# A change to a kernel

A Trainium2 kernel in Tile for eight cores. Each change is traced through the code before it is run; then its result is given, and at the end why.

## The inputs

From the reference program:

~~~python
kernel_name = 'mk_adaln_d1_jaxref_r8_61d2ea'
~~~

The reference program's inputs, by name, type and shape, before any split over the cores:

~~~text
L0_attn_x: bfloat16 [4, 512, 128]
L0_attn_Wd_q_w: bfloat16 [128, 64]
L0_attn_Wd_q_b: bfloat16 [64]
L0_attn_Wu_q_w: bfloat16 [64, 128]
L0_attn_Wu_q_b: bfloat16 [128]
L0_attn_Wq_r_w: bfloat16 [64, 128]
L0_attn_Wq_r_b: bfloat16 [128]
L0_attn_Wk_r_w: bfloat16 [128, 128]
L0_attn_Wk_r_b: bfloat16 [128]
L0_attn_Wd_kv_w: bfloat16 [128, 64]
L0_attn_Wd_kv_b: bfloat16 [64]
L0_attn_Wu_k_w: bfloat16 [64, 128]
L0_attn_Wu_k_b: bfloat16 [128]
L0_attn_Wu_v_w: bfloat16 [64, 128]
L0_attn_Wu_v_b: bfloat16 [128]
L0_attn_Wo_w: bfloat16 [128, 128]
L0_attn_Wo_b: bfloat16 [128]
L0_ffn_Wg: bfloat16 [128, 8]
L0_ffn_W1: bfloat16 [8, 128, 512]
L0_ffn_b1: bfloat16 [8, 512]
L0_ffn_W2: bfloat16 [8, 512, 128]
L0_ffn_b2: bfloat16 [8, 128]
L0_c: bfloat16 [4, 128]
L0_wmod: bfloat16 [128, 768]
~~~

## The kernel

This version passes the check below.

~~~python
from contextlib import ExitStack
import numpy as np
import concourse.bass as bass
from concourse import mybir
from concourse.libnrt import PhysicalAddress, get_dma_mask_from_physical, logical_to_physical_core_id
F32, BF, F16, I32 = mybir.dt.float32, mybir.dt.bfloat16, mybir.dt.float16, mybir.dt.int32
ALU = mybir.AluOpType
ACT = mybir.ActivationFunctionType
AX = mybir.AxisListType
GROUP = [list(range(8))]
D, S, NQ, H, HD, E, FF = 128, 512, 256, 16, 8, 8, 512
TOPK = 512
NT = 64
SLACK = 0.125
SAFE = 80.0
BIAS_MM = {1, 2}
FOLDED = (4, 5, 6, 7)
WARM1, WARM2 = 10, 0
def input_shard_spec():
    return {"L0_attn_x": (("core_a", "core_b"), None, None), "L0_c": (("core_a", "core_b"), None)}
def _consts():
    import ml_dtypes
    p = np.arange(128)
    hb = (p[:, None] // 8 == p[None, :] // 8).astype(float)
    oz = np.zeros((128, 4, 32))
    for r in range(4):
        oz[:, r, 8 * r : 8 * r + 8] = 1
    drop = np.eye(128) - (p[:, None] == 127)
    c16 = np.concatenate([hb, oz.reshape(128, 128), drop], 1).astype(np.float16)
    rmask = ((p[:, None] // 8) % 4 == np.arange(4)[None]).astype(np.float32)
    hmask = (p[:, None] // 8 == np.arange(16)[None]).astype(np.float32)
    c32 = np.concatenate([rmask, hmask], 1).astype(np.float32)
    pos = np.arange(S, dtype=np.float32)
    ang = pos * np.float32(1.0 / 64)
    cs, sn = np.cos(ang), np.sin(ang)
    rope = np.stack([cs - 1, cs - 1, -sn, sn])
    rope = rope.astype(np.float32)
    rope = np.ascontiguousarray(rope.reshape(4, 2, 128, 2).transpose(0, 1, 3, 2)).reshape(4, S)
    sel = np.zeros((4, 32))
    sel[0, 0] = sel[1, 1] = sel[2, 0] = sel[3, 1] = 1
    iota = np.repeat(np.arange(1, NT + 1)[:, None], 8, 1).reshape(1, -1)
    iota = np.broadcast_to(iota, (128, NT * 8)).astype(ml_dtypes.bfloat16)
    return c16, c32, rope, sel.astype(np.float16), iota
def kernel(tc, ins, outs):
    nc = tc.nc
    pe, act, dve, pool, sp = nc.tensor, nc.scalar, nc.vector, nc.gpsimd, nc.sync
    A = {k[len("L0_") :]: v for k, v in ins.items()}
    out = outs[0]
    c16_h, c32_h, rope_h, sel_h, iota_h = _consts()
    c16_d = nc.inline_tensor(c16_h, name="k_c16")
    c32_d = nc.inline_tensor(c32_h, name="k_c32")
    rope_d = nc.inline_tensor(rope_h, name="k_rope")
    sel_d = nc.inline_tensor(sel_h, name="k_sel")
    iota_d = nc.inline_tensor(iota_h, name="k_iota")
    row = lambda ap: ap[:].rearrange("(o n) -> o n", o=1)
    with ExitStack() as es:
        sb = es.enter_context(tc.sbuf_pool(name="sb", bufs=1))
        def T(shape, dt, name):
            return sb.tile(shape, dt, name=name)
        region = ExitStack()
        region.enter_context(tc.manual_schedule())
        col = lambda ap: ap[:].rearrange("(n o) -> n o", o=1)
        xt = T([128, 4, 128], BF, "xt")
        sp.dma_start(out=xt[:].rearrange("p (h n) d -> p h n d", h=2), in_=A["attn_x"][0].rearrange("(h p n) d -> p h n d", p=128, n=2))
        act.preload_act_table_set("natural_log_exp_and_others")
        wmod = T([128, 768], BF, "wmod")
        act.dma_start(out=wmod[:], in_=A["wmod"][:, :])
        wq2 = T([64, 2, 128], BF, "wq2")
        act.dma_start(out=wq2[:, 1, :], in_=A["attn_Wu_q_w"][:, :])
        ident = T([128, 128], F16, "ident")
        pool.memset(ident[:], 0.0)
        pool.affine_select(out=ident[:], in_=ident[:], pattern=[[-1, 128]], compare_op=ALU.not_equal, fill=1.0, base=0, channel_multiplier=1)
        b1w = T([128, 3, FF], BF, "b1w")
        ccol = T([128, 1], BF, "ccol")
        bdc = T([128, 1], BF, "bdc")
        bcol = T([128, 4], BF, "bcol")
        with nc.allow_non_contiguous_dma(reason="single columns"):
            pool.dma_start(out=ccol[:], in_=A["c"][:, :].rearrange("o d -> d o"))
            pool.dma_start(out=bdc[0:64, :], in_=col(A["attn_Wd_q_b"]))
            for i, k in enumerate(("Wq_r_b", "Wu_q_b", "Wu_v_b", "Wk_r_b")):
                pool.dma_start(out=bcol[:, i : i + 1], in_=col(A["attn_" + k]))
                if i == 1:
                    pool.dma_start(out=bdc[64:128, :], in_=col(A["attn_Wd_kv_b"]))
        b1x = T([128, E - FOLDED[0], FF], BF, "b1x")
        last = T([1, 128], F16, "last")
        ones16 = T([128, 128], F16, "ones16")
        dve.memset(ones16[:], 1.0)
        eps = T([128, 1], F32, "eps")
        dve.memset(eps[:], 1e-5)
        onesb = T([128, 256], BF, "onesb")
        dve.memset(onesb[:], 1.0)
        brw = T([128, 3, 128], BF, "brw")
        dve.memset(brw[:, 0, :], 1.0078125 / TOPK / NT)
        dve.memset(brw[:, 1, :], -1.359375 / 2048 / NT)
        dve.memset(brw[:, 2, :], 1.359375 / 2048)
        dve.memset(b1x[:], 0.0)
        wd = T([128, 128], BF, "wd")
        sp.dma_start(out=wd[:, 0:64], in_=A["attn_Wd_q_w"][:, :])
        sp.dma_start(out=wd[:, 64:128], in_=A["attn_Wd_kv_w"][:, :])
        wkv = T([128, 2, 128], BF, "wkv")
        sp.dma_start(out=wkv[64:128, 0, :], in_=A["attn_Wu_k_w"][:, :])
        wkr = T([128, 128], BF, "wkr")
        sp.dma_start(out=wkr[:], in_=A["attn_Wk_r_w"][:, :])
        sp.dma_start(out=wq2[:, 0, :], in_=A["attn_Wq_r_w"][:, :])
        sp.dma_start(out=wkv[64:128, 1, :], in_=A["attn_Wu_v_w"][:, :])
        c32 = T([128, 20], F32, "c32")
        sp.dma_start(out=c32[:], in_=c32_d[:, :])
        rmask, hmask = c32[:, 0:4], c32[:, 4:20]
        c16 = T([128, 384], F16, "c16")
        sp.dma_start(out=c16[:], in_=c16_d[:, :])
        hb, oz, drop = c16[:, 0:128], c16[:, 128:256], c16[:, 256:384]
        rope = T([4, S], F32, "rope")
        sp.dma_start(out=rope[:], in_=rope_d[:, :])
        sel = T([4, 32], F16, "sel")
        sp.dma_start(out=sel[:], in_=sel_d[:, :])
        wo = T([128, 128], BF, "wo")
        sp.dma_start(out=wo[:], in_=A["attn_Wo_w"][:, :])
        bo = T([1, 128], BF, "bo")
        sp.dma_start(out=bo[:], in_=row(A["attn_Wo_b"]))
        w1 = T([128, E, FF], BF, "w1")
        w2 = T([128, E, 4, 128], BF, "w2")
        b1e = T([1, FF], BF, "b1e")
        sp.dma_start(out=b1e[:], in_=A["ffn_b1"][E - 1 : E, :])
        sp.dma_start(out=b1x[127:128], in_=A["ffn_b1"][FOLDED[0] :, :].rearrange("(o e) f -> o e f", o=1))
        b1r = T([32, 128], BF, "b1r")
        sp.dma_start(out=b1r[:], in_=A["ffn_b1"][:, :].rearrange("e (c f) -> (e c) f", f=128))
        for i in range(2):
            e = slice(4 * i, 4 * i + 4)
            sp.dma_start(out=w1[:, e, :], in_=A["ffn_W1"][e].rearrange("e d f -> d e f"))
        for i in range(2):
            e = slice(4 * i, 4 * i + 4)
            sp.dma_start(out=w2[:, e], in_=A["ffn_W2"][e].rearrange("e (c p) h -> p e c h", p=128))
        wg = T([128, E], BF, "wg")
        sp.dma_start(out=wg[:], in_=A["ffn_Wg"][:, :])
        b2 = T([E, 128], BF, "b2")
        sp.dma_start(out=b2[:], in_=A["ffn_b2"][:, :])
        iota = T([128, NT, 8], BF, "iota")
        sp.dma_start(out=iota[:].rearrange("p a b -> p (a b)"), in_=iota_d[:, :])
        pid_pool = nc.gpsimd.partition_id()
        off_pool = nc.gpsimd.snap((pid_pool % 2) * NQ)
        nhalf_pool = nc.gpsimd.snap((pid_pool % 2) * 2)
        xof = T([128, 2, 128], F32, "xof")
        hr = T([128, NQ], F16, "hr")
        w1x = T([128, E, FF], F16, "w1x")
        mx1 = T([128, 128], F16, "mx1")
        vz = T([128, 4, H, 32], F16, "vz")
        KT = T([128, S], F16, "KT")
        QM = T([128, 4, NQ], F16, "QM")
        KT0 = T([32, S], F16, "KT0")
        QM0 = T([32, NQ], F16, "QM0")
        modc = T([128, 4], F32, "modc")
        gab = T([128, 2, 128], F16, "gab")
        wog = T([128, 128], F16, "wog")
        bog = T([1, 128], F16, "bog")
        b2g = T([128, 128], F16, "b2g")
        w2g = T([128, E, 4, 128], F16, "w2g")
        b1c = T([128, 32], F32, "b1c")
        flag = T([1, 1], I32, "flag")
        attnT = T([128, NQ], F16, "attnT")
        MM = dict(skip_group_check=True)
        bq = T([128, 1], F32, "bq")
        gr = T([128, 256], F32, "gr")
        bvc = T([128, 1], F16, "bvc")
        zbs = T([128, 1], F16, "zbs")
        sa16 = T([128, 1], F16, "sa16")
        zk = T([128, 4], F16, "zk")
        z4 = T([128, 4], F16, "z4")
        ropeq = T([4, NQ], F32, "ropeq")
        scc = T([128, 128], F16, "scc")
        hT = T([128, S], F16, "hT")
        wkc = T([128, 128], F16, "wkc")
        wqc = T([128, 132], F16, "wqc")
        wvc = T([128, 128], F16, "wvc")
        sq = T([128, S + NQ], BF, "sq")
        og = T([128, 8, 256], BF, "og")
        qf = T([128, NQ], F16, "qf")
        attn = ExitStack()
        pA = attn.enter_context(tc.psum_pool(name="pA", bufs=1))
        nd = pA.tile([128, 512], F32, name="nd")
        aux = pA.tile([128, 512], F32, name="aux")
        num, den = nd[:, 0:NQ], nd[:, NQ : 2 * NQ]
        pools = {}
        ppool = attn.enter_context(tc.sbuf_pool(name="pp", bufs=5))
        SC = lambda g: (pools["p1"] if g % 2 else pA).tile([128, 1536], F32, name="sc")
        units = [(4 * j + r, half) for r in (1, 2, 3, 0) for half in range(2) for j in (1, 2, 3, 0)]
        groups = [units[i : i + 3] for i in range(0, len(units), 3)]
        first = set()
        def scores(g, fill=512):
            us, sc = groups[g], SC(g)
            if fill:
                pe.matmul(sc[:, 0:fill], lhsT=ident[:], rhs=hT[:, 0:fill], start=True, stop=True, **MM)
            for t in range(2):
                for i, (h, half) in enumerate(us):
                    j, r = h // 4, h % 4
                    kt = 2 * half + t
                    kk, qq = (KT[32 * j : 32 * j + 32], QM[32 * j : 32 * j + 32, r, :]) if h else (KT0, QM0[:])
                    pe.matmul(sc[:, 512 * i + 256 * t : 512 * i + 256 * t + 256], lhsT=kk[:, 128 * kt : 128 * kt + 128], rhs=qq, start=True, stop=True, tile_position=(32 * j, 0), **MM)
            return sc
        pts, pss = {}, {}
        def exps(g, sc):
            w = 512 * len(groups[g])
            pt = ppool.tile([128, 1536], BF, name="pt")
            act.activation(pt[:, 0:w], sc[:, 0:w], ACT.Exp, scale=1.0 / 12)
            pts[g] = pt
        def sums(g):
            n = len(groups[g])
            ps = ppool.tile([128, 3, NQ], BF, name="ps")
            pv = pts[g][:, 0 : 512 * n].rearrange("p (i t q) -> p i t q", i=n, t=2)
            dve.tensor_tensor(ps[:, 0:n, :], pv[:, :, 0, :], pv[:, :, 1, :], ALU.add)
            pss[g] = ps
        def values(b, part):
            for k, which in (((0, 0), (1, 0)), ((0, 1),))[part]:
                for u in range(4 * b, 4 * b + 4):
                    (h, half), (g, i) = units[u], divmod(u, 3)
                    j, r = h // 4, h % 4
                    kt = 2 * half + k
                    st_ = j not in first
                    first.add(j)
                    lhsT, rhs, dst = (vz[:, kt, h, :], pts[g][:, 512 * i + 256 * k : 512 * i + 256 * k + 256], num) if which == 0 else (oz[:, 32 * r : 32 * r + 32], pss[g][:, i, :], den)
                    pe.matmul(dst[32 * j : 32 * j + 32, :], lhsT=lhsT, rhs=rhs, start=st_, stop=b == 7, tile_position=(0, 32 * j), **MM)
        with tc.psum_pool(name="p0", bufs=1) as p0:
            pid_pe = nc.tensor.partition_id()
            off_pe = nc.tensor.snap((pid_pe % 2) * NQ)
            B = [p0.tile([128, 512], F32, name=f"B{i}") for i in range(3)]
            wdp, wqp, wkp, wvp = B[0][:, 0:128], B[0][:, 256:388], aux[:, 256:384], B[0][:, 0:128]
            modp, bqp, zbp, bvp = B[1][:, 0:4], B[1][:, 8:9], B[1][:, 9:10], B[0][:, 400:401]
            htp = [nd[:, 0:256], B[2][:, 0:256]]
            ktp, qtp, vp = [B[2][:, 0:256], nd[:, 0:256]], aux[:, 0:256], aux
            pe.matmul(B[0][:, 401:402], lhsT=ident[:], rhs=ident[:, 0:1], start=True, stop=True, **MM)
            dum0 = SC(0)
            def keep(n):
                for _ in range(n):
                    pe.matmul(dum0[:, 0:256], lhsT=ident[:], rhs=onesb[:], start=True, stop=True, **MM)
            keep(10)
            sce = T([128, 1], F32, "sce")
            act.activation(sce[:], ccol[:], ACT.Exp, scale=-1.0)
            st = T([128, 4, 6], F32, "st")
            mv = T([128, 4, 2], F32, "mv")
            scr = T([128, 1], F32, "scr")
            ccf = T([128, 1], F32, "ccf")
            scf = T([128, 1], F32, "scf")
            sc1 = T([128, 1], F16, "sc1")
            agg = lambda n: dve.bn_aggr(mv[:, n, :], st[:, n, :])
            dve.bn_stats(st[:, 0, :], xt[:, 0, :])
            dve.bn_stats(st[:, 1, :], xt[:, 1, :])
            agg(0)
            dve.bn_stats(st[:, 2, :], xt[:, 2, :])
            agg(1)
            dve.bn_stats(st[:, 3, :], xt[:, 3, :])
            agg(2)
            dve.tensor_copy(ccf[:], ccol[:])
            agg(3)
            dve.tensor_scalar(sce[:], sce[:], 1.0, None, ALU.add)
            pe.matmul(wdp, lhsT=wd[:], rhs=ident[:], start=True, stop=True, **MM)
            keep(2)
            wdT = T([128, 128], F16, "wdT")
            lnv = T([128, 4], F32, "lnv")
            act.activation(lnv[:], mv[:, :, 1], ACT.Ln, bias=eps[:], scale=1.0)
            rs = T([128, 4], F32, "rs")
            act.activation(rs[:], lnv[:], ACT.Exp, scale=-0.5)
            act.activation(wdT[:], wdp, ACT.Copy)
            dve.reciprocal(scr[:], sce[:])
            dve.tensor_scalar(scf[:], ccf[:], scr[:], None, ALU.mult)
            dve.tensor_copy(sc1[:], scf[:])
            act.activation(scc[:], ones16[:], ACT.Copy, scale=scf[:])
            xn = T([128, 4, 128], F16, "xn")
            def norm(n):
                dve.tensor_scalar(xn[:, n, :], xt[:, n, :], mv[:, n, 0:1], rs[:, n : n + 1], ALU.subtract, ALU.mult)
                pe.matmul(htp[n // 2][:, 128 * (n % 2) : 128 * (n % 2) + 128], lhsT=xn[:, n, :], rhs=ident[:], start=True, stop=True, **MM)
            for i, j in enumerate((0, 1, 3, 4)):
                pe.matmul(modp[:, i : i + 1], lhsT=wmod[:, 128 * j : 128 * j + 128], rhs=sc1[:], start=True, stop=i % 2 == 0, **MM)
                if i % 2:
                    pe.matmul(modp[:, i : i + 1], lhsT=ident[:], rhs=ones16[:, 0:1], start=False, stop=True, **MM)
            norm(2)
            norm(3)
            keep(2)
            dve.tensor_copy(modc[:], modp)
            pe.matmul(wkp, lhsT=wdT[64:128, :], rhs=wkv[64:128, 0, :], start=True, stop=False, **MM)
            pe.matmul(wkp, lhsT=ident[:], rhs=wkr[:], start=False, stop=True, **MM)
            norm(0)
            norm(1)
            for i in range(2):
                pe.matmul(wqp[:, 0:128], lhsT=wdT[0:64, :], rhs=wq2[:, i, :], start=i == 0, stop=i == 1, **MM)
            for o, c in ((128, slice(0, 2)), (130, slice(1, 2)), (131, slice(0, 1))):
                pe.matmul(wqp[:, o : o + c.stop - c.start], lhsT=wdT[0:64, :], rhs=wq2[:, 0, c], start=True, stop=True, **MM)
            act.activation(hT[:, 256:512], htp[1], ACT.Copy, scale=modc[:, 1:2])
            act.activation(wkc[:], wkp, ACT.Copy)
            act.activation(wqc[:], wqp, ACT.Copy)
            dve.tensor_copy(sa16[:], modc[:, 0:1])
            dve.tensor_scalar(hT[:, 0:256], htp[0], modc[:, 1:2], None, ALU.mult)
            pool.memset(vz[:], 0.0)
            pool.tensor_copy(xof[:], xt[:, bass.ds(nhalf_pool, 2), :])
            for z, w in ((zk, wkr), (z4, ident)):
                pool.tensor_copy(z[:, 0:2], w[:, 0:2])
                pool.tensor_copy(z[:, 2:3], w[:, 1:2])
                pool.tensor_copy(z[:, 3:4], w[:, 0:1])
            pool.tensor_copy(ropeq[:], rope[:, bass.ds(off_pool, NQ)])
            qown = hT[:, bass.ds(off_pe, NQ)]
            for i in range(2):
                pe.matmul(bqp, lhsT=wq2[:, i, :], rhs=bdc[0:64, :], start=i == 0, stop=False, **MM)
            pe.matmul(zbp, lhsT=wq2[:, 0, :], rhs=bdc[0:64, :], start=False, stop=False, **MM)
            for i in range(2):
                pe.matmul(bqp, lhsT=ident[:], rhs=bcol[:, i : i + 1], start=False, stop=False, **MM)
            pe.matmul(zbp, lhsT=ident[:], rhs=bcol[:, 0:1], start=False, stop=True, **MM)
            pe.matmul(ktp[1], lhsT=wkc[:], rhs=hT[:, 256:512], start=True, stop=True, **MM)
            pe.matmul(ktp[0], lhsT=wkc[:], rhs=hT[:, 0:256], start=True, stop=True, **MM)
            pe.matmul(bqp, lhsT=wqc[:, 0:128], rhs=sa16[:], start=False, stop=True, **MM)
            pe.matmul(qtp, lhsT=wqc[:, 0:128], rhs=qown, start=True, stop=True, **MM)
            pe.matmul(wvp, lhsT=wdT[64:128, :], rhs=wkv[64:128, 1, :], start=True, stop=True, **MM)
            keep(4)
            dve.tensor_copy(bq[:], bqp)
            act.activation(KT[:, 0:256], ktp[0], ACT.Copy)
            act.activation(KT[:, 256:512], ktp[1], ACT.Copy)
            dve.tensor_copy(zbs[:], zbp)
            dve.tensor_scalar(QM[:, 1, :], qtp, bq[:], rmask[:, 1:2], ALU.add, ALU.mult)
            act.activation(wvc[:], wvp, ACT.Copy)
            sc0 = scores(0, 0)
            exps(0, sc0)
            pe.matmul(bvp, lhsT=wkv[64:128, 1, :], rhs=bdc[64:128, :], start=True, stop=False, **MM)
            pe.matmul(bvp, lhsT=ident[:], rhs=bcol[:, 2:3], start=False, stop=False, **MM)
            pe.matmul(bvp, lhsT=wvc[:], rhs=sa16[:], start=False, stop=True, **MM)
            dve.tensor_scalar(qf[:], qtp, bq[:], None, ALU.add)
            dve.tensor_copy(bvc[:], bvp)
            for r in (2, 3, 0):
                pool.tensor_scalar(QM[:, r, :], qf[:], rmask[:, r : r + 1], None, ALU.mult)
        with attn, tc.psum_pool(name="p1", bufs=1) as p1:
            pools["p1"] = p1
            scs = [sc0, scores(1)]
            for i, j in enumerate((2, 5)):
                pe.matmul(nd[:, 128 * i : 128 * i + 128], lhsT=scc[:], rhs=wmod[:, 128 * j : 128 * j + 128], start=True, stop=True, **MM)
            dve.tensor_copy(gr[:], nd[:, 0:256])
            for n in range(4):
                pe.matmul(vp[:, 128 * n : 128 * n + 128], lhsT=hT[:, 128 * n : 128 * n + 128], rhs=wvc[:], start=True, stop=True, **MM)
            for n in range(4):
                vzn = vz[:, n].rearrange("p h m -> p (h m)")
                vzv = bass.AP(vzn.tensor, vzn.offset, [list(vzn.ap[0]), [128, 4], [40, 4], [1, 8]])
                dve.tensor_copy(vzv, vp[:, 128 * n : 128 * n + 128].rearrange("p (j r d) -> p j r d", j=4, r=4))
            zt = T([4, S + NQ], F16, "zt")
            zb = T([4, 2], F32, "zb")
            nm = T([128, 2], F32, "nm")
            bad = T([128, 1], BF, "bad")
            bof = T([1, 128], F32, "bof")
            gm = T([128, 256], F32, "gm")
            gs = T([128, 256], F32, "gs")
            def rope_zk():
                for i, (w, z) in enumerate(((wqc[:, 128:132], zbs[:]), (zk[:], bcol[:, 3:4]))):
                    pe.matmul(nd[0:4, i : i + 1], lhsT=z4[:], rhs=z, start=True, stop=False, **MM)
                    pe.matmul(nd[0:4, i : i + 1], lhsT=w, rhs=sa16[:], start=False, stop=True, **MM)
                pe.matmul(aux[0:4, :], lhsT=zk[:], rhs=hT[:], start=True, stop=True, **MM)
                dve.tensor_copy(zb[:], nd[0:4, 0:2])
                dve.scalar_tensor_tensor(zt[:, 0:S], aux[0:4, :], zb[:, 1:2], rope[:], ALU.add, ALU.mult)
            def rope_zq():
                pe.matmul(aux[0:4, 0:NQ], lhsT=wqc[:, 128:132], rhs=qown, start=True, stop=True, **MM)
                dve.scalar_tensor_tensor(zt[:, S:], aux[0:4, 0:NQ], zb[:, 0:1], ropeq[:], ALU.add, ALU.mult)
            def rope_k():
                pe.matmul(aux[0:32, :], lhsT=sel[:], rhs=zt[:, 0:S], start=True, stop=True, **MM)
                dve.tensor_tensor(KT0[:], aux[0:32, :], KT[0:32, :], ALU.add)
            def rope_q():
                pe.matmul(aux[0:32, 0:NQ], lhsT=sel[:], rhs=zt[:, S:], start=True, stop=True, **MM)
                pe.matmul(aux[0:1, 256:384], lhsT=bvc[:], rhs=wo[:], start=True, stop=True, **MM)
                pe.matmul(aux[:, 384:416], lhsT=b1r[:], rhs=ident[0:32, 0:32], start=True, stop=True, **MM)
                dve.tensor_tensor(QM0[:], aux[0:32, 0:NQ], QM[0:32, 0, :], ALU.add)
                dve.tensor_tensor(bof[:], aux[0:1, 256:384], bo[:], ALU.add)
                dve.tensor_copy(b1c[:], aux[:, 384:416])
            def fold_wo():
                pool.tensor_tensor(wog[:], wo[:], gab[:, 0, :], ALU.mult)
                pool.tensor_tensor(bog[:], bof[:], gab[0:1, 0, :], ALU.mult)
            def squares():
                pool.tensor_tensor(sq[:, 0:S], KT[:], KT[:], ALU.mult)
                pool.tensor_tensor(sq[:, S:], qf[:], qf[:], ALU.mult)
            def squares0k():
                pool.tensor_tensor(sq[0:8, 0:S], KT0[0:8, :], KT0[0:8, :], ALU.mult)
            def squares0q():
                pool.tensor_tensor(sq[0:8, S:], QM0[0:8, :], QM0[0:8, :], ALU.mult)
            def norm_k():
                pe.matmul(aux[:], lhsT=hb, rhs=sq[:, 0:S], start=True, stop=True, **MM)
                dve.reduce_max(nm[:, 0:1], aux[:], axis=AX.X)
            def norm_q():
                pe.matmul(aux[:, 0:NQ], lhsT=hb, rhs=sq[:, S:], start=True, stop=True, **MM)
                dve.reduce_max(nm[:, 1:2], aux[:, 0:NQ], axis=AX.X)
                dve.tensor_scalar(bad[:], nm[:, 0:1], nm[:, 1:2], float((12 * SAFE) ** 2), ALU.mult, ALU.is_ge)
            def guard():
                gd = SC(1)
                fold_w1(FOLDED[-1], gd[:, 512:1024])
                pe.matmul(gd[:, 0:1], lhsT=ones16[:], rhs=bad[:], start=True, stop=True, **MM)
                dve.tensor_copy(flag[:], gd[0:1, 0:1])
                act.activation(w1x[:, FOLDED[-1], :], gd[:, 512:1024], ACT.Copy)
            def gates():
                pool.tensor_scalar(gs[:], gr[:], 0.0, 2.0, ALU.is_ge, ALU.mult)
                pool.tensor_scalar(gs[:], gs[:], -1.0, None, ALU.add)
                pool.tensor_tensor(gm[:], gs[:], gr[:], ALU.mult)
                pool.tensor_scalar(gm[:], gm[:], 0.25, None, ALU.max)
                pool.tensor_tensor(gab[:].rearrange("p a b -> p (a b)"), gs[:], gm[:], ALU.mult)
            def zero_b1():
                pool.memset(og[:], 0.0)
                pool.memset(b1w[:], 0.0)
                sp.dma_start(out=b1w[0:1], in_=A["ffn_b1"][0:3, :].rearrange("e (o f) -> o e f", o=1))
            def fold_w2(e):
                pool.tensor_tensor(w2g[:, e], w2[:, e], gab[:, 1:2, :].to_broadcast([128, 4, 128]), ALU.mult)
            def fold_b2():
                pool.memset(b2g[:], 0.0)
                pool.tensor_tensor(b2g[0:E, :], b2[:], gab[0:E, 1, :], ALU.mult)
            def mod_w1():
                pool.memset(hr[:], 1.0)
                pool.memset(last[:], 0.0)
                pool.memset(last[:, 127:128], 1.0)
                pool.tensor_scalar(mx1[:, 0:127], drop[:, 0:127], modc[:, 3:4], None, ALU.mult)
                pool.tensor_copy(mx1[:, 127:128], modc[:, 2:3])
            def fold_w1(e, dst=aux[:]):
                tail = e == FOLDED[-1]
                pe.matmul(dst, lhsT=mx1[:], rhs=w1[:, e, :], start=True, stop=not tail, **MM)
                if tail:
                    pe.matmul(dst, lhsT=last[:], rhs=b1e[:], start=False, stop=True, **MM)
                else:
                    dve.tensor_tensor(w1x[:, e, :], dst, b1x[:, e - FOLDED[0], :], ALU.add)
            w1f = [lambda e=e: fold_w1(e) for e in FOLDED]
            w2f = [lambda e=e: fold_w2(e) for e in range(E)]
            extra = [[mod_w1, squares, gates], [rope_zk], [rope_zq], [rope_k, squares0k], [rope_q, squares0q, fold_wo], [w1f[0], w2f[0], w2f[1], zero_b1], [w1f[1]], [norm_k], [norm_q], [w1f[2], fold_b2, w2f[2], w2f[3], w2f[4]], [guard, w2f[5], w2f[6], w2f[7]]]
            after = {2: 0, 3: 1, 4: 2, 6: 3, 7: 4, 8: 5, 10: 6}
            pend = []
            fill = [512, 320, 320, 320, 320, 128, 128, 128, 320]
            for g, us in enumerate(groups):
                if g:
                    exps(g, scs[g])
                    sums(g - 1)
                while pend:
                    values(pend.pop(), 1)
                if g in after:
                    values(after[g], 0)
                    pend.append(after[g])
                for f in extra[g]:
                    f()
                if g + 2 < len(groups):
                    scs.append(scores(g + 2, fill[g]))
            values(6, 1)
            sums(10)
            values(7, 0)
            values(7, 1)
            fl = nc.values_load(flag[0:1, 0:1], min_val=0, max_val=256)
            with tc.If(fl > 0):
                with tc.sbuf_pool(name="sp3", bufs=1) as s3:
                    ps = SC(1)
                    sps, sc3, num3, den3 = ps[:, 0:512], ps[:, 512:768], ps[:, 1024:1280], ps[:, 1280:1536]
                    dve.tensor_copy(KT[0:8, :], KT0[0:8, :])
                    dve.tensor_copy(QM[0:32, 0, :], QM0[:])
                    qall = s3.tile([128, NQ], F16, name="qall")
                    dve.tensor_tensor(qall[:], QM[:, 0, :], QM[:, 1, :], ALU.add)
                    dve.tensor_tensor(qall[:], qall[:], QM[:, 2, :], ALU.add)
                    dve.tensor_tensor(qall[:], qall[:], QM[:, 3, :], ALU.add)
                    vt = s3.tile([128, 4, 128], F16, name="vt")
                    for n in range(4):
                        vzn = vz[:, n].rearrange("p h m -> p (h m)")
                        vzv = bass.AP(vzn.tensor, vzn.offset, [list(vzn.ap[0]), [128, 4], [40, 4], [1, 8]])
                        dve.tensor_copy(vt[:, n, :].rearrange("p (j r d) -> p j r d", j=4, r=4), vzv)
                    hcol = s3.tile([128, 1], F32, name="hcol")
                    mx = s3.tile([128, 2], F32, name="mx")
                    mh = s3.tile([128, 2, 128], BF, name="mh")
                    qh = s3.tile([128, NQ], F16, name="qh")
                    pt3 = s3.tile([128, NQ], BF, name="pt3")
                    rd3 = s3.tile([128, NQ], F32, name="rd3")
                    acc3 = s3.tile([128, NQ], F32, name="acc3")
                    dve.memset(acc3[:], 0.0)
                    with tc.For_i(0, H, 1) as h:
                        dve.tensor_copy(hcol[:], hmask[:, bass.ds(h, 1)])
                        dve.tensor_scalar(qh[:], qall[:], hcol[:], None, ALU.mult)
                        for qt in range(2):
                            pe.matmul(sps, lhsT=qh[:, 128 * qt : 128 * qt + 128], rhs=KT[:], start=True, stop=True, **MM)
                            dve.reduce_max(mx[:, qt : qt + 1], sps, axis=AX.X)
                            dve.tensor_scalar(mh[:, qt, :], ident[:], mx[:, qt : qt + 1], -1.0, ALU.mult, ALU.mult)
                        for kt in range(4):
                            for qt in range(2):
                                q = slice(128 * qt, 128 * qt + 128)
                                pe.matmul(sc3[:, q], lhsT=KT[:, 128 * kt : 128 * kt + 128], rhs=qh[:, q], start=True, stop=False, **MM)
                                pe.matmul(sc3[:, q], lhsT=ones16[:], rhs=mh[:, qt, :], start=False, stop=True, **MM)
                            act.activation(pt3[:], sc3, ACT.Exp, scale=1.0 / 12)
                            pe.matmul(num3, lhsT=vt[:, kt, :], rhs=pt3[:], start=kt == 0, stop=kt == 3, **MM)
                            pe.matmul(den3, lhsT=ones16[:], rhs=pt3[:], start=False, stop=kt == 3, **MM)
                        dve.reciprocal(rd3[:], den3)
                        dve.scalar_tensor_tensor(rd3[:], num3, hcol[:], rd3[:], ALU.mult, ALU.mult)
                        dve.tensor_tensor(acc3[:], acc3[:], rd3[:], ALU.add)
                    dve.tensor_copy(num, acc3[:])
                    dve.memset(den, 1.0)
            dum = SC(0)
            def warm(n, dst=dum):
                for _ in range(n):
                    pe.matmul(dst[:, 0:256], lhsT=ident[:], rhs=hT[:, 0:256], start=True, stop=True, **MM)
            x1p = aux[:, 0:NQ]
            for n in range(2):
                pe.matmul(x1p[:, 128 * n : 128 * n + 128], lhsT=onesb[0:1, 0:128], rhs=bog[:], start=n == 0, stop=False, **MM)
            warm(3)
            dens = T([128, NQ], F32, "dens")
            for n in range(2):
                q = slice(128 * n, 128 * n + 128)
                act.activation(dens[:, q], den[:, q], ACT.Ln)
            for n in range(2):
                q = slice(128 * n, 128 * n + 128)
                act.activation(dens[:, q], dens[:, q], ACT.Exp, scale=-1.0)
                dve.tensor_tensor(attnT[:, q], num[:, q], dens[:, q], ALU.mult)
            for n in range(2):
                q = slice(128 * n, 128 * n + 128)
                pe.matmul(x1p[:, q], lhsT=attnT[:, q], rhs=wog[:], start=False, stop=True, **MM)
            x1 = T([128, 2, 128], F32, "x1")
            dve.tensor_tensor(x1[:].rearrange("p n d -> p (n d)"), x1p, xof[:].rearrange("p n d -> p (n d)"), ALU.add)
            warm(WARM1)
        with tc.psum_pool(name="p4", bufs=1) as p4:
            HP = lambda shape, dt=F32: p4.tile(shape, dt, name="hp", bufs=3)
            MS = lambda shape: p4.tile(shape, F32, name="ms", bufs=1)
            ypb = [p4.tile([128, 512], F32, name=f"yp{i}") for i in range(4)]
            yp = lambda e, n: ypb[(0, 0, 1, 1, 2, 2, 3, 0)[e]][:, 256 * ((0, 1, 0, 1, 0, 1, 0, 0)[e]) + 128 * n : 256 * ((0, 1, 0, 1, 0, 1, 0, 0)[e]) + 128 * n + 128]
            st2 = T([128, 2, 6], F32, "st2")
            mv2 = T([128, 2, 2], F32, "mv2")
            for n in range(2):
                dve.bn_stats(st2[:, n, :], x1[:, n, :])
            for n in range(2):
                dve.bn_aggr(mv2[:, n, :], st2[:, n, :])
            ln2 = T([128, 2], F32, "ln2")
            act.activation(ln2[:], mv2[:, :, 1], ACT.Ln, bias=eps[:], scale=1.0)
            rs2 = T([128, 2], F32, "rs2")
            act.activation(rs2[:], ln2[:], ACT.Exp, scale=-0.5)
            act.preload_act_table_set("gelu_and_others")
            xn2 = T([128, 2, 128], F16, "xn2")
            h2 = T([128, NQ], F16, "h2")
            wm = MS([128, 256])
            warm(WARM2, wm)
            h2p = [HP([128, 128]) for _ in range(2)]
            lgp = HP([128, 2, E])
            for n in range(2):
                dve.tensor_scalar(xn2[:, n, :], x1[:, n, :], mv2[:, n, 0:1], rs2[:, n : n + 1], ALU.subtract, ALU.mult)
                pe.matmul(h2p[n][:], lhsT=xn2[:, n, :], rhs=ident[:], start=True, stop=True, **MM)
            warm(2, wm)
            for n in range(2):
                q = slice(128 * n, 128 * n + 128)
                dve.tensor_scalar(h2[:, q], h2p[n][:], modc[:, 3:4], modc[:, 2:3], ALU.mult, ALU.add)
                act.activation(hr[0:127, q], h2p[n][0:127, :], ACT.Copy)
                pe.matmul(lgp[:, n, :], lhsT=h2[:, q], rhs=wg[:], start=True, stop=True, **MM)
            lg = T([128, E, 2], F32, "lg")
            dve.tensor_copy(lg[:], lgp[:].rearrange("p n e -> p e n"))
            lx = T([128, 8, 2], F32, "lx")
            with tc.collective(replica_groups=GROUP, shared_outs=[lx[:]], sems=1) as cc:
                (recv,) = cc.sems
                cc.remote_dma_broadcast_einops(lx[:], lg[:], remote_sem=recv, rearrange="R p S n -> S p R n")
                cc.wait_inc(recv, 16, acquire=[lx[:]])
            gt = T([128, E, 2], F32, "gt")
            mk = T([128, 8, 2], F32, "mk")
            msk = T([128, 8, 2], F32, "msk")
            rr = [T([128, 16], F32, f"rr{i}") for i in range(3)]
            db = [T([128, 16], BF, f"db{i}") for i in range(3)]
            nn = [T([128, 1], F32, f"nn{i}") for i in range(3)]
            lxf = lx[:].rearrange("p r n -> p (r n)")
            def bracket():
                pn = T([128, 2], BF, "pn")
                scrap = T([128, 16], F32, "scrap")
                dve.tensor_scalar(scrap[:], lxf, 1e-20, 0.0, ALU.max, ALU.add, accum_out=pn[:, 0:1])
                dve.tensor_scalar(scrap[:], lxf, 0.0, 0.0, ALU.min, ALU.add, accum_out=pn[:, 1:2])
                br = MS([128, 2])
                pe.matmul(br[:, 0:1], lhsT=brw[:, 0, :], rhs=pn[:, 0:1], start=True, stop=False, **MM)
                pe.matmul(br[:, 0:1], lhsT=brw[:, 1, :], rhs=pn[:, 1:2], start=False, stop=True, **MM)
                pe.matmul(br[:, 1:2], lhsT=brw[:, 2, :], rhs=pn[:, 1:2], start=True, stop=True, **MM)
                rw = T([128, 1], F32, "rw")
                dve.reciprocal(rw[:], br[:, 0:1])
                dve.tensor_scalar(rr[0][:], lxf, br[:, 1:2], rw[:], ALU.subtract, ALU.mult)
                dve.tensor_scalar(db[0][:], rr[0][:], -1.0, float(NT), ALU.max, ALU.min)
            def search(it, *hooks):
                cnt = MS([128, NT])
                for v0 in (0, 8):
                    ind = T([128, NT, 8], BF, f"ind{v0}")
                    dve.tensor_tensor(ind[:], db[it][:, v0 : v0 + 8].unsqueeze(1).to_broadcast([128, NT, 8]), iota[:], ALU.is_ge)
                    for v in range(8):
                        pe.matmul(cnt[:], lhsT=ones16[:], rhs=ind[:, :, v], start=(v0 + v == 0), stop=(v0 + v == 15), **MM)
                for f in hooks:
                    f()
                junk = T([128, NT], F32, "junk")
                off = -SLACK if it < 2 else 0.0
                dve.tensor_scalar(junk[:], cnt[:], float(TOPK) - 0.5, off, ALU.is_ge, ALU.add, accum_out=nn[it][:])
                if it < 2:
                    s = NT / (1.0 + SLACK)
                    dve.tensor_scalar(db[it + 1][:], rr[it][:], nn[it][:], s, ALU.subtract, ALU.mult)
                else:
                    dve.tensor_scalar(msk[:].rearrange("p r n -> p (r n)"), db[2][:], nn[2][:], None, ALU.is_ge)
            def refine(it):
                s = NT / (1.0 + SLACK)
                dve.tensor_scalar(rr[it + 1][:], rr[it][:], nn[it][:], s, ALU.subtract, ALU.mult)
            def gate_act():
                act.activation(gt[:], lg[:], ACT.Tanh, scale=0.5)
            def gate_dve():
                dve.tensor_scalar(gt[:], gt[:], 0.5, 0.5, ALU.mult, ALU.add)
            hids = {}
            def w1mm(k):
                e, c2 = k // 2, k % 2
                if c2 == 0:
                    hids[e] = hpool.tile([128, 4, NQ], BF, name="hid")
                hp = HP([128, 2, NQ])
                bm = k in BIAS_MM
                fold = e in FOLDED
                for t in range(2):
                    c = 2 * c2 + t
                    if bm:
                        pe.matmul(hp[:, t, :], lhsT=b1w[:, e, 128 * c : 128 * c + 128], rhs=onesb[:], start=True, stop=False, **MM)
                    pe.matmul(hp[:, t, :], lhsT=(w1x if fold else w1)[:, e, 128 * c : 128 * c + 128], rhs=hr[:] if fold else h2[:], start=not bm, stop=True, **MM)
                if bm or fold:
                    act.activation(hids[e][:, 2 * c2 : 2 * c2 + 2, :], hp[:], ACT.Gelu)
                else:
                    for t in range(2):
                        c = 2 * c2 + t
                        act.activation(hids[e][:, c, :], hp[:, t, :], ACT.Gelu, bias=b1c[:, 4 * e + c : 4 * e + c + 1])
            def w2mm(e):
                for n in range(2):
                    for c in range(4):
                        pe.matmul(yp(e, n), lhsT=hids[e][:, c, 128 * n : 128 * n + 128], rhs=w2g[:, e, c, :], start=(n == 0 and c == 0 and e in (0, 2, 4, 6, 7)), stop=c == 3, **MM)
            acc = T([128, 2, 128], F32, "acc")
            ob = T([128, 2, 128], BF, "ob")
            wt = T([128, E, 2], F32, "wt")
            wt16 = T([128, 2, 128], F16, "wt16")
            pool.memset(wt16[:], 0.0)
            wtT = T([128, NQ], F16, "wtT")
            def exchange():
                with tc.collective(replica_groups=GROUP, shared_outs=[mk[:]], sems=1) as cc:
                    (recv,) = cc.sems
                    cc.remote_dma_broadcast_einops(mk[:], msk[:], remote_sem=recv, rearrange="R p S n -> S p R n")
                    cc.wait_inc(recv, 16, acquire=[mk[:]])
                dve.tensor_tensor(wt[:], mk[:], gt[:], ALU.mult)
                pool.tensor_copy(wt16[:, :, 0:E], wt[:].rearrange("p e n -> p n e"))
            def combine(e):
                for n in range(2):
                    dve.scalar_tensor_tensor(ob[:, n, :] if e == E - 1 else acc[:, n, :], yp(e, n), wt[:, e, n : n + 1], x1[:, n, :] if e == 4 else acc[:, n, :], ALU.mult, ALU.add)
            ye = [T([128, 512], F16, f"ye{i}") for i in range(2)]
            dg = [T([128, 128], F16, f"dg{i}") for i in range(8)]
            def early(i):
                dve.tensor_copy(ye[i][:], ypb[i][:])
            def weights():
                for i in range(8):
                    e, n = i // 2, i % 2
                    (dve if i < 5 else pool).tensor_scalar(dg[i][:], ident[:], wt[:, e, n : n + 1], None, ALU.mult)
            fb = {}
            def bias2a():
                fb["a"] = bp = MS([128, 512])
                for n in range(2):
                    pe.matmul(bp[:, 256 + 128 * n : 384 + 128 * n], lhsT=wt16[:, n, :], rhs=ident[:], start=n == 0, stop=True, **MM)
                dve.tensor_copy(wtT[:], bp[:, 256:512])
            def bias2b():
                bp = MS([128, 512])
                for n in range(2):
                    o = bp[:, 128 * n : 128 * n + 128]
                    pe.matmul(o, lhsT=wtT[:, 128 * n : 128 * n + 128], rhs=b2g[:], start=n == 0, stop=False, **MM)
                    for e in range(4):
                        pe.matmul(o, lhsT=dg[2 * e + n][:], rhs=ye[e // 2][:, 256 * (e % 2) + 128 * n : 256 * (e % 2) + 128 * n + 128], start=False, stop=e == 3, **MM)
                dve.tensor_tensor(acc[:].rearrange("p n d -> p (n d)"), acc[:].rearrange("p n d -> p (n d)"), bp[:, 0:256], ALU.add)
            hpool = es.enter_context(tc.sbuf_pool(name="hp", bufs=3))
            pre = {6: [gate_act], 9: [lambda: search(1, lambda: refine(0), lambda: early(0))], 14: [bias2a]}
            mid = {3: [bracket], 5: [lambda: search(0)], 11: [lambda: search(2, lambda: refine(1), gate_dve, lambda: early(1)), exchange, weights]}
            w1mm(0)
            w1mm(1)
            w1mm(2)
            for k in range(3, 16):
                for f in pre.get(k, []):
                    f()
                w1mm(k)
                for f in mid.get(k, []):
                    f()
                if k % 2 == 1:
                    w2mm((k - 3) // 2)
            combine(4)
            combine(5)
            combine(6)
            bias2b()
            w2mm(7)
            combine(7)
            dst = out[:, :, :].rearrange("b s d -> (b s) d").rearrange("(r p n) d -> p r (n d)", p=128, n=2)
            sp.dma_start(out=dst[:, 0, :], in_=ob[:].rearrange("p n d -> p (n d)"))
            hv = [slice(0, 64), slice(64, 128)]
            with tc.collective(replica_groups=GROUP, shared_outs=[og[:]], sems=2) as cc:
                for arm in tc.SwitchCoreId([mybir.EngineType.Pool], n=128):
                    rank, me = arm.logical % 8, arm.pa.phys
                    phys = [logical_to_physical_core_id(arm.logical - rank + r, arm.node_id_4) for r in range(8)]
                    if rank:
                        root = PhysicalAddress.from_phys(phys[0], node_id=arm.node_id_4)
                        for recv, h in zip(cc.sems, hv):
                            cc.remote_dma(og[h, rank, :], ob[h].rearrange("p n d -> p (n d)"), remote_sem=recv, pid=root.pnc, routing_id=root.rid, dma_engine_mask=get_dma_mask_from_physical(me, phys[0]))
                    else:
                        cc.wait_entry_barrier(synchronizes=[og[:]])
                        for recv, h in zip(cc.sems, hv):
                            cc.wait_inc(recv, sum(bin(get_dma_mask_from_physical(p, me)).count("1") for p in phys[1:]), acquire=[og[h]])
            for h in hv:
                sp.dma_start(out=dst[h, 1:8, :], in_=og[h, 1:8, :])
        region.close()
~~~

## The check

Each version is built for the chip and then run in the instruction-level simulator with its race detector on. The run must end, and the outputs must be finite and agree with the reference within bounds. A version can fail by a data race, a semaphore race, a deadlock, NaN or inf, wrong values, a read of memory that it has not written, or a refusal by the build. The simulator fills memory that was never written with NaN and refuses most reads of bytes that still belong to an earlier tile. Tile gives a tile its slot at its first write; tiles of one tag take their slots in the order in which the code first writes them, while other ready work may be reordered; a deadlock over slots is found when the kernel is built. The race detector takes semaphore waits and drains, with what follows from them, as order. Queue order serves between TensorE's matmuls and transposes, except in the row-tile case below; on another engine it does not order a compute instruction's write after an earlier compute instruction's read, whatever the distance. It also counts as data races, when nothing orders them, two engines on one PSUM bank and 32-partition quadrant, reads included; two matmuls from different row tiles of one tiling mode into one bank and quadrant; and two Pool instructions in which different Q7 cores both read or both write the same 16 partitions, the cores being counted from each operand's start partition. A wait on an engine's compute instruction covers its earlier compute instructions. Most reads of SBUF or PSUM bytes last written under another tensor's name are refused, padding included.

## Change 1, to the kernel above

~~~diff
--- before.py
+++ after.py
@@ -383,8 +383,7 @@
                 gd = SC(1)
                 fold_w1(FOLDED[-1], gd[:, 512:1024])
                 pe.matmul(gd[:, 0:1], lhsT=ones16[:], rhs=bad[:], start=True, stop=True, **MM)
-                dve.tensor_copy(flag[:], gd[0:1, 0:1])
-                act.activation(w1x[:, FOLDED[-1], :], gd[:, 512:1024], ACT.Copy)
+                return gd
             def gates():
                 pool.tensor_scalar(gs[:], gr[:], 0.0, 2.0, ALU.is_ge, ALU.mult)
                 pool.tensor_scalar(gs[:], gs[:], -1.0, None, ALU.add)
@@ -415,10 +414,10 @@
                     dve.tensor_tensor(w1x[:, e, :], dst, b1x[:, e - FOLDED[0], :], ALU.add)
             w1f = [lambda e=e: fold_w1(e) for e in FOLDED]
             w2f = [lambda e=e: fold_w2(e) for e in range(E)]
-            extra = [[mod_w1, squares, gates], [rope_zk], [rope_zq], [rope_k, squares0k], [rope_q, squares0q, fold_wo], [w1f[0], w2f[0], w2f[1], zero_b1], [w1f[1]], [norm_k], [norm_q], [w1f[2], fold_b2, w2f[2], w2f[3], w2f[4]], [guard, w2f[5], w2f[6], w2f[7]]]
+            extra = [[mod_w1, squares, gates], [rope_zk], [rope_zq], [rope_k, squares0k], [rope_q, squares0q, fold_wo], [w1f[0], w2f[0], w2f[1], zero_b1], [w1f[1]], [norm_k], [norm_q], [w1f[2], fold_b2, w2f[2], w2f[3], w2f[4]], [w2f[5], w2f[6], w2f[7], guard]]
             after = {2: 0, 3: 1, 4: 2, 6: 3, 7: 4, 8: 5, 10: 6}
             pend = []
-            fill = [512, 320, 320, 320, 320, 128, 128, 128, 320]
+            fill = [512, 320, 320, 192, 0, 128, 128, 128, 320]
             for g, us in enumerate(groups):
                 if g:
                     exps(g, scs[g])
@@ -429,11 +428,13 @@
                     values(after[g], 0)
                     pend.append(after[g])
                 for f in extra[g]:
-                    f()
+                    gd = f()
                 if g + 2 < len(groups):
                     scs.append(scores(g + 2, fill[g]))
             values(6, 1)
             sums(10)
+            dve.tensor_copy(flag[:], gd[0:1, 0:1])
+            act.activation(w1x[:, FOLDED[-1], :], gd[:, 512:1024], ACT.Copy)
             values(7, 0)
             values(7, 1)
             fl = nc.values_load(flag[0:1, 0:1], min_val=0, max_val=256)
@@ -558,8 +559,10 @@
                 pe.matmul(br[:, 1:2], lhsT=brw[:, 2, :], rhs=pn[:, 1:2], start=True, stop=True, **MM)
                 rw = T([128, 1], F32, "rw")
                 dve.reciprocal(rw[:], br[:, 0:1])
-                dve.tensor_scalar(rr[0][:], lxf, br[:, 1:2], rw[:], ALU.subtract, ALU.mult)
-                dve.tensor_scalar(db[0][:], rr[0][:], -1.0, float(NT), ALU.max, ALU.min)
+                lo = T([128, 1], F32, "lo")
+                dve.tensor_copy(lo[:], br[:, 1:2])
+                dve.tensor_scalar(db[0][:], lxf, lo[:], rw[:], ALU.subtract, ALU.mult)
+                return lambda: dve.tensor_scalar(rr[0][:], lxf, lo[:], rw[:], ALU.subtract, ALU.mult)
             def search(it, *hooks):
                 cnt = MS([128, NT])
                 for v0 in (0, 8):
@@ -618,36 +621,53 @@
                     (recv,) = cc.sems
                     cc.remote_dma_broadcast_einops(mk[:], msk[:], remote_sem=recv, rearrange="R p S n -> S p R n")
                     cc.wait_inc(recv, 16, acquire=[mk[:]])
+                early(1)
+                early(2)
                 dve.tensor_tensor(wt[:], mk[:], gt[:], ALU.mult)
                 pool.tensor_copy(wt16[:, :, 0:E], wt[:].rearrange("p e n -> p n e"))
             def combine(e):
                 for n in range(2):
-                    dve.scalar_tensor_tensor(ob[:, n, :] if e == E - 1 else acc[:, n, :], yp(e, n), wt[:, e, n : n + 1], x1[:, n, :] if e == 4 else acc[:, n, :], ALU.mult, ALU.add)
-            ye = [T([128, 512], F16, f"ye{i}") for i in range(2)]
-            dg = [T([128, 128], F16, f"dg{i}") for i in range(8)]
+                    dve.scalar_tensor_tensor(ob[:, n, :] if e == E - 1 else acc[:, n, :], yp(e, n), wt[:, e, n : n + 1], x1[:, n, :] if e == 5 else acc[:, n, :], ALU.mult, ALU.add)
+            ye = [T([128, 512], F16, f"ye{i}") for i in range(3)]
+            dg = [T([128, 128], F16, f"dg{i}") for i in range(10)]
             def early(i):
-                dve.tensor_copy(ye[i][:], ypb[i][:])
+                if i == 0:
+                    act.activation(ye[i][:], ypb[i][:], ACT.Copy)
+                elif i == 1:
+                    dve.tensor_copy(ye[i][:], ypb[i][:])
+                else:
+                    dve.tensor_copy(ye[i][:, 0:256], ypb[i][:, 0:256])
             def weights():
-                for i in range(8):
+                for i in range(10):
                     e, n = i // 2, i % 2
-                    (dve if i < 5 else pool).tensor_scalar(dg[i][:], ident[:], wt[:, e, n : n + 1], None, ALU.mult)
+                    if i == 6:
+                        act.activation(dg[i][:], ident[:], ACT.Copy, scale=wt[:, e, n : n + 1])
+                    else:
+                        (dve if i < 6 else pool).tensor_scalar(dg[i][:], ident[:], wt[:, e, n : n + 1], None, ALU.mult)
             fb = {}
             def bias2a():
                 fb["a"] = bp = MS([128, 512])
                 for n in range(2):
                     pe.matmul(bp[:, 256 + 128 * n : 384 + 128 * n], lhsT=wt16[:, n, :], rhs=ident[:], start=n == 0, stop=True, **MM)
-                dve.tensor_copy(wtT[:], bp[:, 256:512])
+                act.activation(wtT[:], bp[:, 256:512], ACT.Copy)
             def bias2b():
                 bp = MS([128, 512])
                 for n in range(2):
                     o = bp[:, 128 * n : 128 * n + 128]
                     pe.matmul(o, lhsT=wtT[:, 128 * n : 128 * n + 128], rhs=b2g[:], start=n == 0, stop=False, **MM)
-                    for e in range(4):
-                        pe.matmul(o, lhsT=dg[2 * e + n][:], rhs=ye[e // 2][:, 256 * (e % 2) + 128 * n : 256 * (e % 2) + 128 * n + 128], start=False, stop=e == 3, **MM)
+                    for e in range(5):
+                        pe.matmul(o, lhsT=dg[2 * e + n][:], rhs=ye[e // 2][:, 256 * (e % 2) + 128 * n : 256 * (e % 2) + 128 * n + 128], start=False, stop=e == 4, **MM)
                 dve.tensor_tensor(acc[:].rearrange("p n d -> p (n d)"), acc[:].rearrange("p n d -> p (n d)"), bp[:, 0:256], ALU.add)
             hpool = es.enter_context(tc.sbuf_pool(name="hp", bufs=3))
-            pre = {6: [gate_act], 9: [lambda: search(1, lambda: refine(0), lambda: early(0))], 14: [bias2a]}
-            mid = {3: [bracket], 5: [lambda: search(0)], 11: [lambda: search(2, lambda: refine(1), gate_dve, lambda: early(1)), exchange, weights]}
+            fin = {}
+            pre = {6: [gate_act], 8: [lambda: early(0)]}
+            mid = {
+                3: [lambda: fin.update(rr0=bracket())],
+                5: [lambda: search(0, lambda: fin["rr0"]())],
+                7: [lambda: search(1, lambda: refine(0))],
+                10: [lambda: search(2, lambda: refine(1), gate_dve), exchange, weights],
+                14: [bias2a],
+            }
             w1mm(0)
             w1mm(1)
             w1mm(2)
@@ -659,7 +679,6 @@
                     f()
                 if k % 2 == 1:
                     w2mm((k - 3) // 2)
-            combine(4)
             combine(5)
             combine(6)
             bias2b()
~~~

### Trace

1. Hunks in order.
 - `guard`: the two reads of `gd` are removed and the function returns `gd` (tag `sc`, pool `p1`, 3 banks).
 - `extra[10]`: `guard` moves to last place. `fill`: entries 3 and 4 become 192 and 0.
 - Loop: `gd = f()`. After `sums(10)`: the `flag` copy (DVE) and the `w1x[:, 7]` copy (ScalarE).
 - `bracket`: new `lo` [128,1] F32; `db[0]` is computed directly without a clamp; `rr[0]` is returned as a lambda.
 - `exchange`: `early(1)` and `early(2)` are added after the receive. `combine`: `x1` enters at e == 5. `ye` grows to 3, `dg` to 10.
 - `early`: three variants. `weights`: index 6 on ScalarE. `bias2a`: copy on ScalarE. `bias2b`: 5 experts.
 - `pre`/`mid`: searches move to k = 5, 7, 10; `exchange, weights` to 10; `bias2a` to mid 14. `combine(4)` is removed.

2. Is `gd` the right object after the loop? There are 32 units in groups of 3, so 11 groups, g = 0..10. The last f of `extra[10]` is `guard`, so `gd` is the tile and earlier `None` values are overwritten. Its slot in `p1` was last used by `scores(9)`, read by `exps(9)` at g = 9. Between the writes and the moved reads come `values(6, 1)` and `sums(10)`, which touch `nd` and SBUF. The next `SC(1)` is inside `tc.If(fl > 0)`, after `flag` is read. `flag` reads bank 0 of the tile and ScalarE reads bank 1, so the two readers share no bank. The line `gd = f()` in the last trip closes it.

3. Does `fill = 0` at g = 4 remove a needed write or order? `if fill:` skips the matmul for `scores(6)`. The score matmuls write 512 columns per unit with `start=True`, so no column depends on the filler. The slot's old reader is `exps(4)`, and the first score matmul now carries that wait. `exps(4)` itself waited for `scores(4)`, which orders the row tiles of the two groups. Within the group each unit has its own bank and a single j. The Trainium skill's TensorE page says matmuls start and complete in program order, so later score matmuls stand behind the one that waited. No fault here.

4. Does the unclamped `db[0]` change the search? It is compared with `iota` values 1 to 64 by `is_ge`. A value above 64 passes all, and a value below 1 passes none, with or without the clamp to [-1, 64]. `lo` and `rw` are both F32 [128,1] SBUF pointer scalars. `rr[0]` is written by the hook `fin["rr0"]()` inside `search(0)`, before `nn[0]` and before `db[1]` reads `rr[0]`; `refine(0)` runs at k = 7, later still. `fin` is filled at k = 3. The values are kept.

5. Are the accumulators complete when `early` reads them? The loop line is `w2mm((k - 3) // 2)` for odd k, after the mid hooks. By hand: k = 3 gives e = 0, k = 5 gives 1, k = 7 gives 2, k = 9 gives 3, k = 11 gives 4, k = 13 gives 5, k = 15 gives 6.
 - `early(0)`, pre 8: `ypb[0]` holds experts 0 and 1, written at k = 3 and 5. Good.
 - `early(1)`, in `exchange` at mid 10: `ypb[1]` holds experts 2 and 3, written at k = 7 and 9. Good.
 - `early(2)`, also mid 10: it reads `ypb[2][:, 0:256]`. The table `(0, 0, 1, 1, 2, 2, 3, 0)` puts experts 4 and 5 in bank 2, expert 4 at columns 0 to 255.

6. Who writes `ypb[2]` before that read? `w2mm(4)` is called at k = 11, one trip after mid 10. The last call before it is `w2mm(3)` at k = 9, into `ypb[1]`. `hids[4]` is ready after `w1mm(9)`, but readiness does not move the call. Could other code write the bank? `ypb` is written only in `w2mm`, through `yp`; `hp` and `ms` are separate tags. Could the scheduler move `w2mm(4)` earlier? Its later write depends, as a write after read, on the earlier traced `early(2)`, so no reordering turns the read into one after the write. The region also runs under `manual_schedule()`.

7. Consequence: `dve.tensor_copy(ye[i][:, 0:256], ypb[i][:, 0:256])` reads a PSUM tile with no previous write under that name. The bank holds what earlier pools' tiles left, or nothing. A tile gets its slot at its first write, so this read comes before the tile has one. The fault is on every schedule and all eight cores. If the read were allowed, `ye[2]` would feed `bias2b` at e = 4, so expert 4's contribution would be lost or garbage, and `combine(4)` no longer adds it.

8. Remaining places. `weights` fills `dg[0..9]`, with `scale=wt[...]` as a legal [128,1] F32 SBUF pointer. `ACT.Copy` is in every table set, so Gelu's set stays. `bias2b` uses `dg[2e+n]` for e = 0..4 with the matching columns of `ye[e // 2]`. `acc` is first written by `combine(5)` from `x1`. `bias2a` at mid 14 follows `wt16`'s fill at k = 10. `p4` stays at 3 + 1 + 4 = 8 banks. SBUF grows by about 1.5 KiB per partition. None of these fails.

9. Weighing: the only fault found is certain, the read of `ypb[2]` at k = 10 ahead of its first write at k = 11. Whether the builder or the simulator catches it, it is a read of unwritten memory. A slot deadlock or build refusal over the missing slot is the less likely form; wrong values would come only if the read went unchecked. The forecast is a failure by that read.

Verdict before the run: it reads memory that it has not written, or goes out of bounds (chance of passing: 3 in 100).

### Result

The version read memory that it had not written, or went out of bounds.

~~~text
concourse.bass_interp.WorkerFailure: Worker process crashed during simulation: 1 (exit code 1), 2 (exit code 1), 3 (exit code 1), 4 (exit code 1), 5 (exit code 1), 6 (exit code 1), 7 (exit code 1), 8 (exit code 1)
Worker 1 raised RuntimeError: Attempt to read data for psum tensor yp2_772 (id: 23) accessed memory that's potentially conflicting with
- sc_737 (line 184, id: 20)
(The other workers' errors are in this exception's `raised`, and on stderr.)
~~~

## Trying a fix

Steps 6 and 7 found this. The message's `yp2_772` (id 23) is `ypb[2]`, read by `early(2)` at k = 10. `sc_737` (line 184, id 20) is the earlier pool's `sc` tile in those bytes. The read must follow `w2mm(4)` and precede `bias2b`.

~~~diff
--- before.py
+++ after.py
@@ -623,5 +623,4 @@
                     cc.wait_inc(recv, 16, acquire=[mk[:]])
                 early(1)
-                early(2)
                 dve.tensor_tensor(wt[:], mk[:], gt[:], ALU.mult)
                 pool.tensor_copy(wt16[:, :, 0:E], wt[:].rearrange("p e n -> p n e"))
@@ -661,5 +660,5 @@
             hpool = es.enter_context(tc.sbuf_pool(name="hp", bufs=3))
             fin = {}
-            pre = {6: [gate_act], 8: [lambda: early(0)]}
+            pre = {6: [gate_act], 8: [lambda: early(0)], 14: [lambda: early(2)]}
             mid = {
                 3: [lambda: fin.update(rr0=bracket())],
~~~

At the head of k = 14 `ypb[2]` holds experts 4 and 5, written at k = 11 and 13. `early(2)` copies expert 4's 256 columns before `bias2b`, and `combine(5)` reads the rest later. No tile or byte is added. The risk is a second fault hidden behind the crash, in the moved searches, the skipped filler or the ScalarE copies; the recount finds none. Chance of passing: 88 in 100.

The patched version passed the check.

The pass confirms that `early(2)` at the head of k = 14 reads written columns. The patch cures the fault, though it was not run on a chip. It gives up the copy's place beside the exchange, and the copy now also comes after `w2mm(5)`, which it does not need. By the loop's order a call in `pre` at 12, after `w2mm(4)`, would also read written columns. No run tested the change's other hunks alone.

## Why change 1 failed

The deciding rule comes from the check: most reads of bytes that still belong to an earlier tile are refused, and this copy's read was. Before the change, only `combine(4)` and `combine(5)` read `ypb[2]`, after the loop, when both of its experts had been written; the early copies took `ypb[0]` and `ypb[1]` alone.

A chip would be harmed too (not run): `bias2b` would add whatever earlier tiles left in the bank, weighted by `dg[8]` and `dg[9]`, in place of expert 4, whose `combine(4)` is gone.

The trace in hindsight. The forecast was right. Steps 5 and 6 decided it, and both hold.

Step 7 left open whether the bank holds "what earlier pools' tiles left, or nothing", and step 9 left open a slot deadlock or a build refusal. The result settles both: the build went through, and the read met an earlier tile's bytes. The patched version keeps the changes that steps 2 to 4 and 8 closed, and it passed with them. All eight workers crashed, but only one worker's error is printed, so the same form of failure on the other seven is likely.

To carry over. When a change copies an accumulator out earlier or adds one more to the copies, run the loop that issues its writes and check that the read comes after the last write that the copied columns need, in the order within a trip as well.
